# A change to a kernel

A Trainium2 kernel in raw Bass. Each change is traced through the code before it is run; then its result is given, and at the end why.

## The inputs

The reference program's inputs, by name, type and shape:

~~~text
x: float32 [4, 1024, 512]
ctx_1024: float32 [4, 64, 512]
fside_Bx16xSxS2_0: float32 [4, 16, 1024, 64]
L0_xattn_wq: float32 [512, 1024]
L0_xattn_bq: float32 [1024]
L0_xattn_wk: float32 [512, 1024]
L0_xattn_bk: float32 [1024]
L0_xattn_wv: float32 [512, 1024]
L0_xattn_bv: float32 [1024]
L0_xattn_wo: float32 [1024, 512]
L0_xattn_bo: float32 [512]
L0_xattn_ln_g: float32 [512]
L0_xattn_ln_b: float32 [512]
L1_xattn_ln1_g: float32 [512]
L1_xattn_ln1_b: float32 [512]
L1_xattn_ln2_g: float32 [512]
L1_xattn_ln2_b: float32 [512]
L1_xattn_ln3_g: float32 [512]
L1_xattn_ln3_b: float32 [512]
L1_xattn_a1_wq: float32 [512, 512]
L1_xattn_a1_wk: float32 [512, 512]
L1_xattn_a1_wv: float32 [512, 512]
L1_xattn_a1_wo: float32 [512, 512]
L1_xattn_a1_bo: float32 [512]
L1_xattn_a2_wq: float32 [512, 512]
L1_xattn_a2_wk: float32 [512, 512]
L1_xattn_a2_wv: float32 [512, 512]
L1_xattn_a2_wo: float32 [512, 512]
L1_xattn_a2_bo: float32 [512]
L1_xattn_ff_w1: float32 [512, 4096]
L1_xattn_ff_b1: float32 [4096]
L1_xattn_ff_w2: float32 [2048, 512]
L1_xattn_ff_b2: float32 [512]
L1_xattn_d_q1: float32 [1]
L1_xattn_d_k1: float32 [1]
L1_xattn_d_v1: float32 [1]
L1_xattn_d_w1: float32 [1]
L1_xattn_d_q2: float32 [1]
L1_xattn_d_k2: float32 [1]
L1_xattn_d_v2: float32 [1]
L1_xattn_d_w2: float32 [1]
~~~

## The kernel

This version passes the check below. Parts that the changes do not touch are left out, as marked.

~~~python
from contextlib import ExitStack
import concourse.bass as bass
from concourse import mybir
F32 = mybir.dt.float32
F32R = mybir.dt.float32r
BF16 = mybir.dt.bfloat16
FP16 = mybir.dt.float16
ALU = mybir.AluOpType
ACT = mybir.ActivationFunctionType
AX = mybir.AxisListType.X
P = 128
B, S, D = 4, 1024, 512
SC = 64
H = 16
DK0, DH = 64, 32
CH = 512
NC = S // CH
NT = CH // P
KT = D // P
PAIRS = H // 2
HG = H // 4
FF = 2048
FT = FF // P
KEYT = S // P
UNITS = HG * NT * 4
CHUNKS = B * NC
STEPS0 = 2 * NT
ROUND = 12582912.0
HALF = 1024.0
EPS0, EPS1 = 1e-6, 1e-5
Q_LOW, Q_HIGH = -128.0, 127.0
W_HIGH = 255.0
F_ORDER = ("g0", "a0", "g1", "d0", "a1", "g2", "d1", "a2", "g3", "d2", "a3", "d3")
F_STEPS = [(g[0], int(g[1]), i) for g in F_ORDER for i in range(4)]
F_AT = {step: k for k, step in enumerate(F_STEPS)}
NF = len(F_STEPS)
PIECES = 2 * len(F_ORDER)
F_RING = 3
PIECE_END = [4 * (v // 2) + (3 if F_ORDER[v // 2][0] == "d" else 2 * (v % 2) + 1) for v in range(PIECES)]
LAG_T = 5
A_SLOTS = 18
A_TAIL = 12
S_SLOTS = UNITS + LAG_T + 2
M_SLOTS = 23
class Plan:
    def __init__(self, ends, late=range(0)):
        self.ends = ends
        self.late = late
def host_quarters(in_A, in_S, m_slots):
# ... lines 50 to 56 stand in the diff
    for s in range(M_SLOTS):
        ends.append(first + 4 * in_S + 4 * sum(1 for m in m_slots if m <= s))
# ... lines 59 to 65 stand in the diff
def host_plan(n):
    return FROM_A if begins_in_A(n) else FROM_S
def steps_ending(plan, i):
    if not 0 <= i < len(plan.ends):
        return range(0)
    return range(plan.ends[i - 1] // 4 if i else 0, plan.ends[i] // 4)
LAG_HIGH, LAG_LOW, LAG_KEEP = 2, 3, 4
def steps_due(plan, lag, i):
    def ended(i):
        last = max(j - (lag if j in plan.late else 1) for j in range(i - lag, i + 1))
        last = min(last, len(plan.ends) - 1)
        return plan.ends[last] // 4 if last >= 0 else 0
    return range(ended(i - 1), ended(i))
def pieces_due(plan, lag, i):
    return [v + F_RING for k in steps_due(plan, lag, i) for v in range(PIECES - F_RING) if PIECE_END[v] == k]
def piece_order():
    slot, nth, last, count, latest = {}, {}, {}, [0] * 4, [None] * 4
# ... lines 83 to 89 stand in the diff
            slot[n, v], nth[n, v], last[n, v] = i, count[i], latest[i]
            latest[i] = (n, v)
    return slot, nth, last, {key: after for after, key in last.items() if key is not None}
MIXED = ("M0", "N0", "M1", "N1")
FIRST = [(0, "q1"), (0, "k1"), (0, "v1")]
def split_on_chip(key):
    return key[1] in MIXED or key in FIRST
def block_order():
    order, slot = [], {}
    for b in range(B):
        first = [(NC * b + c, name) for c in range(NC) for name in ("M0", "N0", "M1", "N1", "q1", "k1", "v1")]
        later = [(NC * b + c, name) for c in range(NC) for name in ("o1", "q2", "o2")]
        for i, key in enumerate(first):
            slot[key] = (1, 0, 2)[i % 3]
        for key in later:
            slot[key] = 1 if key[1] == "q2" else 0
        order += first + later
    landed, count = {}, [0] * 3
    for key in order:
        count[slot[key]] += 16 if split_on_chip(key) else 32
        landed[key] = count[slot[key]]
    return order, slot, landed
BLOCKS, SLOT, LANDED = block_order()
PIECE_SLOT, PIECE_NTH, PIECE_LAST, PIECE_NEXT = piece_order()
KEPT = {"q1": 0, "k1": 1, "v1": 2, "o1": 3, "q2": 4, "o2": 5}
PREP = ["o1", "q2", "o2"]
PREP_IN = {0: ["o1"], 1: ["q2", "o2"]}
def mixed_row(key):
    n, name = key
    return (0 if name[0] == "M" else 8) + B * int(name[1]) + n // NC
def occupant_before(key):
    same = [k for k in BLOCKS[:BLOCKS.index(key)] if SLOT[k] == SLOT[key]]
    return same[-1] if same else None
def bank_fills():
    first = [("ctxT", i) for i in range(2)] + [("k0", q) for q in range(4)]
    first += [("wqT", m) for m in range(PAIRS)] + [("crow", q, h) for q in range(4) for h in range(2)]
    first += [("M", 0, j, q, h) for j in range(KT) for q in range(2) for h in range(2)] + [("v0", q) for q in range(4)]
    first += [("M", 1, j, q, h) for j in range(KT) for q in range(2) for h in range(2)]
    first += [("N", m, g, h) for m in range(PAIRS) for g in range(2) for h in range(2)]
    first += [("k2", i) for i in range(2)] + [("v2", i) for i in range(2)]
    fills = [(*key, n % 8) for n, key in enumerate(first)]
    for b in range(B):
        for n in range(NC * b, NC * b + NC):
            fills += [("xT", n, k, 2 + k) for k in range(KT)]
            for i in range(STEPS0):
                fills += [("s0", n, i, 0), ("p0T", n, i, 1)]
            fills += [("o0", n, t, 2 + t) for t in range(NT)]
            fills += [("h1T", n, k, k) for k in range(KT)]
            fills += [("q1", n, m, (4, 5, 0, 1)[m]) for m in range(HG)]
            fills += [("k1", n, m, 2 + m) for m in range(HG)]
            fills += [("v1", n, t, t) for t in range(NT)]
        for n in range(NC * b, NC * b + NC):
            fills += [("s1", n, u, 2 * ((u + n) % 2)) for u in range(UNITS)]
            fills += [("p1T", n, u, 4) for u in range(UNITS)]
            fills += [("a1", n, hg, 5) for hg in range(HG)]
            fills += [("o1", n, t, t % 2) for t in range(NT)]
            fills += [("h2T", n, k, 2 + k) for k in range(KT)]
            fills += [("q2", n, m, m) for m in range(HG)]
            for t in range(NT):
                fills += [("s2", n, t, (4, 2)[t % 2]), ("p2T", n, t, 0), ("a2", n, t, 1)]
            fills += [("o2", n, t, (4, 5, 2, 3)[t]) for t in range(NT)]
            fills += [("h3T", n, k, ((0, 1, 4, 5), (4, 5, 0, 1))[n % NC][k]) for k in range(KT)]
    for n in range(CHUNKS):
        fills += [("f", n, k, 6 + k % 2) for k in range(NF)]
    place, count = {}, [0] * 8
    for *key, bank in fills:
        place[tuple(key)] = (bank, count[bank])
        count[bank] += 1
    return place
FILL = bank_fills()
ORDER = {key: n for n, key in enumerate(FILL)}
EARLY_CONSTS = ("L0_xattn_bk", "L0_xattn_bq", "L0_xattn_bv")
N_CONST = 6 + 7 + 8
SPLITS = ["k0a", "k0b", "v0a", "v0b", "o0a", "o0b", "k2", "v2"]
RAWS = ["k0a", "k0b", "q0a", "q0b", "v0a", "v0b", "o0a", "o0b", "k2", "v2"]
N_RAW = 3
SPLIT_END = {"k0a": ("k0", 1), "k0b": ("k0", 3), "v0a": ("v0", 1), "v0b": ("v0", 3), "o0a": ("N", 3, 1, 1),
             "o0b": ("N", 7, 1, 1), "k2": ("k2", 1), "v2": ("v2", 1)}
GROUPS = [("M", half, j) for half in range(2) for j in range(KT)] + [("N", m) for m in range(PAIRS)]
GROUP_DMAS = {"M": 1, "N": 4}
# ... lines 170 to 176 left out
def build(nc, a, out):
    ctx = ExitStack()
    with ctx:
# ... lines 180 to 241 left out
        q1.append(sb("q1_odd", [P, HG, CH], BF16))
        k1.append(sb("k1_odd", [P, HG, CH], BF16))
# ... lines 244 to 257 left out
        (_, mixed2) = scope([("pad_mixed2", [P, 4, 512], F32), ("mixed2", [P, 4, 512], F32)])
        fw_hi, fw_lo = [], []
        unsplit = scope([(f"unsplit{i}", [P, 1024], F32) for i in range(2 * F_RING)])[1::2]
        for i in range(F_RING):
            fw_hi.append(sb(f"fw_hi{i}", [P, 1024], F32R))
            fw_lo.append(sb(f"fw_lo{i}", [P, 1024], F32R))
        fw_hi.append(fourth[0])
        fw_lo.append(fourth[1])
# ... lines 266 to 364 left out
        def wait_filled(eng, key):
            i, n = FILL[key]
            eng.wait_ge(filled[i], n + 1)
# ... lines 368 to 392 left out
        def first_in_S(n):
            return NC * A_SLOTS if begins_in_A(n - 1) else 0
# ... lines 395 to 419 left out
        def _(sp):
# ... lines 421 to 465 left out
            for name in ("q0b", "v0a", "v0b", "o0a", "o0b"):
                load_raw(name)
            wait_emptied(sp, ("crow", 3, 1))
            sp.dma_start(crows.rearrange("b p n -> p b n"), crow_all[:]).then_inc(small_stored.sem, 16)
            for j in range(KT):
                store_rows_M(0, j)
            load_raw("k2")
            for j in range(KT):
                store_rows_M(1, j)
            load_raw("v2")
            for m in range(4):
                store_rows_N(m)
            for m in range(4, PAIRS):
                store_rows_N(m)
            sp.wait_ge(kv2_rounded.sem, kv2_rounded.at(("k2", 1)))
            sp.dma_start(k2s, k2q[:]).then_inc(small_stored.sem, 16)
            sp.wait_ge(kv2_rounded.sem, kv2_rounded.at(("v2", 1)))
            sp.dma_start(v2s.rearrange("(g p) d -> p g d", p=P), v2q[:]).then_inc(small_stored.sem, 16)
            for i in range(STAGED):
                wait_group_stored(sp, len(GROUPS) - STAGED + i)
            sp.wait_ge(small_stored.sem, small_stored.at("v2s"))
            def load_block(key):
                n, name = key
                last = occupant_before(key)
                if last is not None:
                    wait_block_used(sp, last)
                if last in FIRST:
                    sp.wait_ge(block_kept[last], 32)
                if name == "q2":
                    wait_filled(sp, ("a1", n, HG - 1))
                if SLOT[key] == 2 and n >= NC:
                    wait_filled(sp, ("f", NC * (n // NC) - 2, NF - 1))
                if name in PREP:
                    wait_prep_kept(sp, name)
                s = SLOT[key]
                if name in MIXED:
                    sp.dma_start(w_mixed[s][:].rearrange("p k n -> p (k n)"), mixed[mixed_row(key)]).then_inc(w_loaded[s], 16)
                elif key in FIRST:
                    sp.dma_start(w_mixed[s][:], source(name)).then_inc(w_loaded[s], 16)
                else:
                    sp.dma_start(flat(w_hi[s]), kept[KEPT[name], 0]).then_inc(w_loaded[s], 16)
                    sp.dma_start(flat(w_lo[s]), kept[KEPT[name], 1]).then_inc(w_loaded[s], 16)
            def keep_block(key):
                s = SLOT[key]
                sp.wait_ge(block_lo_done.sem, block_lo_done.at((*key, 3)))
                sp.dma_start(kept[KEPT[key[1]], 0], flat(w_hi[s])).then_inc(block_kept[key], 16)
                sp.dma_start(kept[KEPT[key[1]], 1], flat(w_lo[s])).then_inc(block_kept[key], 16)
            def load_piece(n, v):
                r = PIECE_SLOT[n, v]
                if PIECE_LAST[n, v] is not None:
                    before, piece = PIECE_LAST[n, v]
                    wait_filled(sp, ("f", before, PIECE_END[piece]))
                if n == 0:
                    if v >= F_RING:
                        wait_piece_kept(sp, v - F_RING)
                    w, row, col = SOURCE[F_ORDER[v // 2]]
                    if F_ORDER[v // 2][0] == "d":
                        src = a[w][row + 256 * (v % 2):row + 256 * (v % 2) + 256, :]
                    else:
                        src = a[w][:, col + 256 * (v % 2):col + 256 * (v % 2) + 256]
                    n_cols = src.shape[1]
                    sp.dma_start(unsplit[r][:].rearrange("p (k n) -> p k n", n=n_cols),
                                 src.rearrange("(k p) n -> p k n", p=P)).then_inc(raw_piece_loaded[r].sem, 16)
                    return
                if r == F_RING:
                    wait_filled(sp, ("a1", n, HG - 1))
                if n == 1 and v >= PIECES - F_RING:
                    wait_piece_kept(sp, v)
                sp.dma_start(fw_hi[r][:].bitcast(F32), pieces[v, 0]).then_inc(f_loaded[r], 16)
                sp.dma_start(fw_lo[r][:].bitcast(F32), pieces[v, 1]).then_inc(f_loaded[r], 16)
            def keep_piece(v):
                r = PIECE_SLOT[0, v]
                sp.wait_ge(piece_lo_done.sem, piece_lo_done.at(v))
                sp.dma_start(pieces[v, 0], fw_hi[r][:].bitcast(F32)).then_inc(piece_kept[r].sem, 16)
                sp.dma_start(pieces[v, 1], fw_lo[r][:].bitcast(F32)).then_inc(piece_kept[r].sem, 16)
            def feed(n, plan, i):
                if n == 0:
                    for v in pieces_due(plan, LAG_KEEP, i):
                        keep_piece(v)
                for k in steps_ending(plan, i):
                    for v in range(PIECES):
                        after = PIECE_NEXT.get((n, v))
                        if PIECE_END[v] == k and after is not None:
                            if not (begins_in_A(after[0]) and after[1] in (0, 8, 9)):
                                load_piece(*after)
            def load_x(n):
                i = n % 3
                if n >= 3:
                    sp.wait_ge(out_stored[i].sem, out_stored[i].at(n - 3))
                b, c = divmod(n, NC)
                sp.dma_start(x[:, i * NT:i * NT + NT, :],
                             a["x"][b, c * CH:(c + 1) * CH, :].rearrange("(t p) d -> p t d", p=P)).then_inc(x_loaded[i].sem, 16)
            def load_fbias(n, i):
                number = n * STEPS0 + i
                b, c = divmod(n, NC)
                half, t = divmod(i, NT)
                if i >= 3:
                    wait_emptied(sp, ("s0", n, i - 3))
                elif c > 0:
                    wait_emptied(sp, ("s0", n - 1, i - 3 + STEPS0))
                elif n > 0:
                    wait_filled(sp, ("a2", n - 1, NT - 1))
                q = c * CH + t * P
                sp.dma_start(fbias[number % 3][:], a["fside"][b, 8 * half:8 * half + 8, q:q + P, :].rearrange("h p s -> p h s")
                             ).then_inc(fbias_loaded[number % 3], 16)
            def load_batch(b):
                if b > 0:
                    wait_filled(sp, ("a2", NC * b - 1, NT - 1))
                sp.dma_start(crow[:], crows[b]).then_inc(batch_loaded.sem, 16)
                for h in range(4):
                    sp.dma_start(k2[32 * h:32 * h + 32, :, SC * h:SC * h + SC], k2s[32 * h:32 * h + 32, :, b * SC:b * SC + SC]
                                 ).then_inc(batch_loaded.sem, 16)
                for h in range(2):
                    src = v2s[b * SC:b * SC + SC, :].rearrange("s (m h d) -> h s m d", h=2, d=DH)[h]
                    sp.dma_start(v2[64 * h:64 * h + 64, :, DH * h:DH * h + DH], src).then_inc(batch_loaded.sem, 16)
            def load_prep(name):
                p = PREP.index(name)
                if p > 0:
                    sp.wait_ge(prep_lo_done.sem, prep_lo_done.at(PREP[p - 1]))
                sp.dma_start(prep_raw[:], source(name)).then_inc(prep_loaded.sem, 16)
            def keep_prep(name):
                sp.wait_ge(prep_lo_done.sem, prep_lo_done.at(name))
                for part, t in enumerate((prep_hi, prep_lo)):
                    sp.dma_start(kept[KEPT[name], part], flat(t)).then_inc(prep_kept, 16)
            def cross(n):
                b, c = divmod(n, NC)
                if n == 0:
                    load_x(0)
                    load_block((0, "M0"))
                    load_batch(0)
                    for i in range(3):
                        load_fbias(n, i)
                    load_block((0, "N0"))
                    load_block((0, "M1"))
                if c == 0:
                    load_x(n + 1)
                if n < NC:
                    load_prep(PREP_IN[n][0])
                for i in range(3, 7):
                    load_fbias(n, i)
                load_block((n, "N1"))
                load_fbias(n, 7)
                load_block((n, "q1"))
                load_block((n, "k1"))
                load_block((n, "v1"))
                if n == 0:
                    for key in FIRST:
                        keep_block(key)
                if n < NC:
                    keep_prep(PREP_IN[n][0])
                    if n == 1:
                        load_prep(PREP_IN[n][1])
                else:
                    for s in range(A_SLOTS):
                        feed(NC * b - 1, FROM_A, A_SLOTS * c + s)
                if c == 0:
                    for i in range(3):
                        load_fbias(n + 1, i)
                    load_block((n + 1, "M0"))
                    load_block((n + 1, "N0"))
# ... lines 626 to 632 stand in the diff
                if c == NC - 1:
                    wait_block_used(sp, (n, "k1"))
                    sp.wait_ge(rounded.sem, rounded.at(("q1", n, 3)))
                    turn_queries(n - 1)
            def turn_queries(n):
                for h in range(2):
                    sp.dma_start(q1_turned[64 * h:64 * h + 64, :, :], q1[n % NC][64 - 64 * h:128 - 64 * h, :, :]
                                 ).then_inc(q1_turned_loaded.sem, 16)
            def self_attention(n):
                load_block((n, "o1"))
                for s in range(S_SLOTS):
                    if s == 8 and n % NC == NC - 1 and n + 1 < CHUNKS:
                        load_x(n + 1)
                    if n >= 1:
                        feed(n - 1, host_plan(n - 1), first_in_S(n) + s)
                load_block((n, "q2"))
            def middle(n):
                last_of_batch = n % NC == NC - 1
                if n == 0:
                    for v in range(F_RING):
                        load_piece(0, v)
                for s in range(M_SLOTS):
                    if n >= 1:
                        feed(n - 1, host_plan(n - 1), first_in_M(n) + s)
                    if s == 2 and begins_in_A(n):
                        load_piece(n, 0)
                    if n == 0 and s == 8:
                        for v in range(F_RING):
                            keep_piece(v)
                    if s == 4:
                        load_block((n, "o2"))
                    if s == 12 and not last_of_batch:
                        wait_block_used(sp, (n, "q2"))
                        turn_queries(n + 1)
                    if s == 10 and last_of_batch and n + 1 < CHUNKS:
                        load_block((n + 1, "M0"))
                    if s == 18 and last_of_batch and n + 1 < CHUNKS:
                        load_batch(n // NC + 1)
                        for i in range(3):
                            load_fbias(n + 1, i)
                    if s == 19 and last_of_batch and n + 1 < CHUNKS:
                        load_block((n + 1, "N0"))
                if n >= 1:
                    store_out(n - 1)
                if last_of_batch and n + 1 < CHUNKS:
                    load_block((n + 1, "M1"))
            def store_out(n):
                b, c = divmod(n, NC)
                wait_emptied(sp, ("f", n, NF - 2))
                wait_emptied(sp, ("f", n, NF - 1))
                sp.dma_start(out[b, c * CH:(c + 1) * CH, :].rearrange("(t p) d -> p t d", p=P),
                             x[:, n % 3 * NT:n % 3 * NT + NT, :]).then_inc(out_stored[n % 3].sem, 16)
            for b in range(B):
                for n in range(NC * b, NC * b + NC):
                    cross(n)
                for n in range(NC * b, NC * b + NC):
                    self_attention(n)
                    middle(n)
            for k in range(NF):
                feed(CHUNKS - 1, ALONE, k)
            store_out(CHUNKS - 1)
            for n in range(CHUNKS - 3, CHUNKS):
                sp.wait_ge(out_stored[n % 3].sem, out_stored[n % 3].at(n))
        @block.gpsimd
        def _(pool):
            pool.memset(ident[:], 0.0).then_inc(ident_ready, 1)
            pool.memset(mhalf[:], -0.5).then_inc(ident_ready, 1)
            pool.wait_ge(ident_ready, 2)
            pool.affine_select(out=ident[:], in_=ident[:], compare_op=ALU.not_equal, fill=1.0, base=0,
                               pattern=[[-1, P]], channel_multiplier=1).then_inc(ident_ready, 1)
            for i, name in enumerate(SPLITS):
                pool.wait_ge(split_hi_done.sem, split_hi_done.at(name))
                r = RAWS.index(name) % N_RAW
                pool.tensor_tensor(ps_lo[i % 2][:], raw[r][:], ps_hi[i % 2][:].bitcast(F32), ALU.subtract
                                   ).then_inc(split_done.sem, 1)
            def prep_low(name):
                pool.wait_ge(prep_hi_done.sem, prep_hi_done.at(name))
                pool.tensor_tensor(prep_lo[:], prep_raw[:], prep_hi[:].bitcast(F32), ALU.subtract
                                   ).then_inc(prep_lo_done.sem, 1)
            def block_low(key, ks):
# ... lines 713 to 736 left out
            def cross(n):
                def host(s):
                    if n >= NC:
                        feed(NC * (n // NC) - 1, FROM_A, A_SLOTS * (n % NC) + s)
# ... lines 741 to 769 left out
                host(A_TAIL - 1)
                for t in range(NT):
# ... lines 772 to 775 left out
                    host(A_TAIL + t)
                host(A_TAIL + NT)
                host(A_TAIL + NT + 1)
# ... lines 779 to 870 left out
        def _(act):
# ... lines 872 to 999 left out
            def cross(n):
                def host(s):
                    if n >= NC:
                        feed(NC * (n // NC) - 1, FROM_A, A_SLOTS * (n % NC) + s)
# ... lines 1004 to 1032 left out
                for s in range(A_TAIL - 1, A_TAIL + NT):
                    host(s)
                norm_T("h1T", n, "L1_xattn_ln1_g", "L1_xattn_ln1_b", ht_hi)
                host(A_TAIL + NT)
                host(A_TAIL + NT + 1)
# ... lines 1038 to 1104 left out
        def _(dve):
# ... lines 1106 to 1212 left out
            def residual_variance(kind, j, n, t, eps):
                residual((kind, n, t), xs(n, t))
                wait_emptied(dve, (kind, n, t))
                variance(j, n, t, eps)
            def normalise(j, n, t):
                dve.wait_ge(rstd_ready.sem, rstd_ready.at((j, n, t)))
                dve.tensor_scalar(z[:, t, :], xs(n, t), mv[:, t, 0:1], rstd[:, t:t + 1],
                                  ALU.subtract, ALU.mult).then_inc(z_ready.sem, 1)
            def low_T(kind, n, hi, lo):
                for k in range(KT):
                    key = (kind, n, k)
                    dve.wait_ge(hi_done.sem, hi_done.at(key))
                    emptied_bank(lo_part(lo[:, k, :], bank(bank_of(key)), hi[:, k, :]), key)
            def feed(n, plan, i):
                for k in steps_due(plan, 1, i):
                    kind, j, m = F_STEPS[k]
                    key = ("f", n, k)
                    if kind == "a":
                        dve.wait_ge(gelu_done.sem, gelu_done.at((n, j)))
                        wait_filled(dve, key)
                        emptied_bank(dve.scalar_tensor_tensor(gate[:, m, :], bank(bank_of(key)),
                                                              cols["L1_xattn_ff_b1"][:, 4 * j + m:4 * j + m + 1],
                                                              gate[:, m, :], ALU.add, ALU.mult), key)
                    if kind == "d":
                        if j == 0 and m == 0:
                            dve.wait_ge(bias_added.sem, bias_added.at(("ff_b2", n)))
                        residual(key, xs(n, m))
            def cross(n):
                def host(s):
                    if n >= NC:
                        feed(NC * (n // NC) - 1, FROM_A, A_SLOTS * (n % NC) + s)
                host(0)
                for k in range(KT):
                    key = ("xT", n, k)
                    dve.wait_ge(xhi_done.sem, xhi_done.at((n, k)))
                    emptied_bank(lo_part(ht_lo[:, k, :], bank(bank_of(key)), ht_hi[:, k, :]), key)
                for i in range(STEPS0 + 2):
                    if i < STEPS0:
                        number = n * STEPS0 + i
                        key = ("s0", n, i)
                        e = e0[i % 4][:]
                        dve.wait_ge(fbias_ready.sem, fbias_ready.at((n, i)))
                        wait_filled(dve, key)
                        emptied_bank(dve.scalar_tensor_tensor(e.rearrange("p h s -> p (h s)"),
                                                              fbias[number % 3][:].rearrange("p h s -> p (h s)"), 2.0,
                                                              bank(0), ALU.mult, ALU.add), key)
                        wait_emptied(dve, key)
                        link(dve.tensor_reduce(mx[i % 2][:, 0:8], e, AX, ALU.max))
                        landed()
                        top = mx[i % 2][:, 0:8].rearrange("p (g o) -> p g o", o=1).broadcast_to((P, 8, SC))
                        dve.tensor_tensor(e, e, top, ALU.subtract).then_inc(s0_ready.sem, 1)
                    m = i - 1
                    if 0 <= m < STEPS0:
                        dve.wait_ge(e0_done.sem, e0_done.at((n, m)))
                        if m >= 2:
                            dve.wait_ge(p0_ready.sem, p0_ready.at((n, m - 2)))
                        link(dve.tensor_reduce(rs[m % 2][:, 0:8], e0[m % 4][:], AX, ALU.add))
                        landed()
                        dve.reciprocal(rr[m % 2][:, 0:8], rs[m % 2][:, 0:8]).then_inc(sum0_ready.sem, 1)
                    m = i - 2
                    if m >= 0:
                        dve.wait_ge(phi_done.sem, phi_done.at((n, m)))
                        emptied_bank(lo_part(p0_lo[m % 2][:], bank(1), p0_hi[m % 2][:]), ("p0T", n, m))
                    host(1 + i)
                host(A_TAIL - 1)
                dve.wait_ge(bias_added.sem, bias_added.at(("bo", n)))
                for t in range(NT):
                    host(A_TAIL + t)
                    residual_variance("o0", 0, n, t, EPS0)
                    if t >= 1:
                        normalise(1, n, t - 1)
                    xt = xs(n, t)
                    dve.wait_ge(rstd_ready.sem, rstd_ready.at((0, n, t)))
                    link(dve.scalar_tensor_tensor(xt, xt, mv[:, t, 0:1], rows["L0_xattn_ln_g"][:], ALU.subtract, ALU.mult))
                    landed()
                    link(dve.scalar_tensor_tensor(xt, xt, rstd[:, t:t + 1], rows["L0_xattn_ln_b"][:], ALU.mult, ALU.add))
                    landed()
                    variance(1, n, t, EPS1)
                normalise(1, n, NT - 1)
                low_T("h1T", n, ht_hi, ht_lo)
# ... lines 1293 to 1299 stand in the diff
                    if n % NC == 0:
                        quantise(("k1", n, m), k1[n % NC][:, m, :])
                    else:
                        quantise_turned(("k1", n, m), k1[n % NC][:, m, :])
                for t in range(NT):
                    quantise(("v1", n, t), v1[:, n % NC * NT + t, :])
            def weighted_low(n, hg):
                key = ("a1", n, hg)
                dve.wait_ge(hi_done.sem, hi_done.at(key))
                emptied_bank(lo_part(ht_lo[:, hg, :], bank(bank_of(key)), ht_hi[:, hg, :]), key)
            def self_attention(n):
                for s in range(S_SLOTS):
                    if s < UNITS:
                        wait_filled(dve, ("s1", n, s))
                        i = bank_of(("s1", n, s))
                        dve.tensor_reduce(mx1[:, s % 4:s % 4 + 1], psum[:, i:i + 2, :].rearrange("p i n -> p (i n)"),
                                          AX, ALU.max).then_inc(maxed1.sem, 1)
                    if s >= 2 and s % 2 == 0 and s <= UNITS:
                        g = s // 2 - 1
                        at = slice(2 * (g % 4), 2 * (g % 4) + 2)
                        wait_emptied(dve, ("s1", n, 2 * g + 1))
                        link(dve.tensor_scalar(den1[:, at], sum1[:, at], delta[:, 3:4], None, ALU.mult))
                        landed()
                        dve.reciprocal(rec1[:, at], den1[:, at]).then_inc(rec_ready.sem, 1)
                    u = s - LAG_T
                    if 0 <= u < UNITS:
                        key = ("p1T", n, u)
                        wait_filled(dve, key)
                        if u % 4 == 0 and u >= 8:
                            g = u // 4 - 2
                            if g % 4 == 3:
                                wait_filled(dve, ("a1", n, g // 4))
                            else:
                                dve.wait_ge(w1T_used.sem, w1T_used.at((n, g)))
                        emptied_bank(dve.tensor_scalar(w1T[u % 8][:].rearrange("p k q -> p (k q)"),
                                                       bank(bank_of(key)).bitcast(FP16), -HALF, W_HIGH, ALU.add, ALU.min), key)
                    hg, at = divmod(s - LAG_T - 19, 16)
                    if hg >= 0 and at == 0:
                        weighted_low(n, hg)
                    if n >= 1:
                        feed(n - 1, host_plan(n - 1), first_in_S(n) + s)
                weighted_low(n, HG - 1)
            def middle(n):
                def host(s):
                    if n >= 1:
                        feed(n - 1, host_plan(n - 1), first_in_M(n) + s)
                dve.wait_ge(bias_added.sem, bias_added.at(("a1_bo", n)))
                for s in range(NT + 2):
                    host(s)
                    if s < NT:
                        residual_variance("o1", 2, n, s, EPS1)
                    if 1 <= s <= NT:
                        normalise(2, n, s - 1)
                for m in range(HG):
                    host(NT + 2 + m)
                    if m == 0:
                        low_T("h2T", n, ht_hi, ht_lo)
                    quantise(("q2", n, m), q2T[:, m, :])
                for s in range(2 * NT + 1):
                    host(2 * NT + 2 + s)
                    if s < NT:
                        key = ("s2", n, s)
                        i = bank_of(key)
                        wait_filled(dve, key)
                        sc = psum[:, i:i + 2, :].rearrange("p i (h s) -> p (i h) s", s=SC)
                        link(dve.tensor_reduce(mx[s % 2][:], sc, AX, ALU.max))
                        landed()
                        top = mx[s % 2][:].rearrange("p (h o) -> p h o", o=1).broadcast_to((P, H, SC))
                        emptied_bank(dve.tensor_tensor(e2[s][:], sc, top, ALU.subtract), key)
                    t = s - 1
                    if 0 <= t < NT:
                        dve.wait_ge(e2_done.sem, e2_done.at((n, t)))
                        link(dve.tensor_reduce(rs[t][:], e2[t][:], AX, ALU.add))
                        landed()
                        link(dve.tensor_scalar(rs[t][:], rs[t][:], delta[:, 7:8], None, ALU.mult))
                        landed()
                        dve.reciprocal(rr[t][:], rs[t][:]).then_inc(sum2_ready.sem, 1)
                    t = s - 3
                    if 0 <= t < NT:
                        key = ("p2T", n, t)
# ... lines 1380 to 1409 left out
        def _(pe):
# ... lines 1411 to 1563 left out
            def feed(n, plan, i):
                for quarter in range(plan.ends[i - 1] if i else 0, plan.ends[i]):
# ... lines 1566 to 1599 left out
            def cross(n):
                def host(s):
                    if n >= NC:
                        feed(NC * (n // NC) - 1, FROM_A, A_SLOTS * (n % NC) + s)
# ... lines 1604 to 1642 left out
                for t in range(NT):
                    host(A_TAIL + t)
# ... lines 1645 to 1800 left out
~~~

## The check

Each version is built for the chip and then run in the instruction-level simulator with its race detector on. The run must end, and the outputs must be finite and agree with the reference within bounds. A version can fail by a data race, a semaphore race, a deadlock, NaN or inf, wrong values, a read of memory that it has not written, or a refusal by the build. The simulator fills memory that was never written with NaN and refuses most reads of bytes that still belong to an earlier tile.

## Change 1, to the kernel above

~~~diff
--- before.py
+++ after.py
@@ -50,7 +50,7 @@
     ends = []
     for c in range(NC if in_A else 0):
         for s in range(A_SLOTS):
-            ends.append(4 * in_A * c + (4 if s < A_TAIL else (12, 19, 26, 32)[min(s - A_TAIL, 3)]))
+            ends.append(4 * in_A * c + (4 if s < A_TAIL else (7, 10, 13, 16)[min(s - A_TAIL, 3)]))
     first, start = 4 * NC * in_A, len(ends)
     for s in range(S_SLOTS):
         ends.append(min(first + 4 * in_S, first + 4 * in_S * (s + 1) // (S_SLOTS - 1)))
@@ -59,7 +59,8 @@
     assert ends[-1] == 4 * NF
     return Plan(ends, range(start, start + S_SLOTS))
 FROM_S = host_quarters(0, 28, [s for s in range(M_SLOTS) if s not in (16, 21, 22)])
-FROM_A = host_quarters(8, 18, (0, 1, 2, 3, 4, 6, 10, 11, 12, 13, 15, 17, 19, 21))
+IN_A = 4
+FROM_A = host_quarters(IN_A, 24, (0, 1, 2, 3, 4, 6, 8, 10, 11, 12, 12, 13, 15, 17, 19, 21))
 ALONE = Plan([4 * (k + 1) for k in range(NF)])
 def begins_in_A(n):
     return n % NC == NC - 1 and n < CHUNKS - 1
@@ -83,7 +84,7 @@
     for n in range(CHUNKS):
         for v in range(PIECES):
             if begins_in_A(n):
-                i = (3, 2)[v % 2] if v < 8 else (v - 8) % 3
+                i = (3, 2)[v % 2] if v < IN_A else (v - IN_A) % 3
             else:
                 i = (v + 1) % 3
             count[i] += n > 0
@@ -626,7 +627,7 @@
                     load_block((n + 1, "M1"))
                 elif n > NC:
                     wait_filled(sp, ("q1", n, 3))
-                    for v in (8, 9):
+                    for v in (IN_A, IN_A + 1):
                         load_piece(NC * b - 1, v)
                 if n == 1:
                     keep_prep(PREP_IN[n][1])
@@ -1293,7 +1294,7 @@
                 host(A_TAIL + NT)
                 host(A_TAIL + NT + 1)
                 if n % NC == NC - 1 and n > NC:
-                    wait_filled(dve, ("f", NC * (n // NC) - 1, PIECE_END[6]))
+                    wait_filled(dve, ("f", NC * (n // NC) - 1, PIECE_END[IN_A - 2]))
                 for m in range(HG):
                     quantise(("q1", n, m), q1[n % NC][:, m, :])
                 for m in range(HG):
~~~

### Trace

1. The hunks, in order.
 - Plan A tail quarters become 7, 10, 13, 16 (was 12, 19, 26, 32).
 - `FROM_A` uses `IN_A = 4`, 24 steps in S, and a 16-entry M tuple with 12 twice.
 - `piece_order` changes at v = 4 instead of 8: slots for `fw_hi`, `fw_lo` and the counts of `f_loaded`.
 - SP `cross` loads pieces 4 and 5 late, instead of 8 and 9.
 - DVE waits `PIECE_END[2]` instead of `PIECE_END[6]` before quantising `q1`.

2. Does the plan still add up? A gives 16 quarters per chunk, so `first` = 4*2*4 = 32. S adds 96, reaching 128. M adds 4*16 = 64, reaching 192 = 4*48, and the assert holds. In A the ends run 4 (s 0 to 11), 7, 10, 13, 16, 16, 16, then 20 and so on to 32. Chunk 2 ends steps 0 to 3, and chunk 3 ends steps 4 to 7. Closed by the sum.

3. Which pieces do those eight steps need? `PIECE_END` begins 1, 3, 5, 7 for v = 0 to 3 (g0, a0). Their slots are 3, 2, 3, 2. So A uses only slots 3 and 2, and the last slot-3 piece is v = 2. `PIECE_END[IN_A - 2]` = `PIECE_END[2]` = 5, which comes in chunk 3's tail. The DVE wait stands after `host(A_TAIL + NT + 1)`, by which point step 7 has been handed over. This wait matches the new split.

4. Where do the new pieces land? For chunk 1, v = 4, 5, 6, 7, 8, 9 go to slots 0, 1, 2, 0, 1, 2. Chunk 0 uses `(v + 1) % 3`, so its last pieces are v = 23 in slot 0, 21 in slot 1 and 22 in slot 2. Hence `PIECE_NEXT[0, 23]` is (1, 4) and `PIECE_NEXT[0, 21]` is (1, 5).

5. Are (1, 4) and (1, 5) held back by SP's feed? The unchanged line is `if not (begins_in_A(after[0]) and after[1] in (0, 8, 9)):`. It still names 8 and 9. `begins_in_A(1)` is true, but 4 and 5 are not in the tuple, so feed loads them. `PIECE_END[21]` = 43 and `PIECE_END[23]` = 47; both are in chunk 0's last steps, hosted by `middle(1)`. The DMAs go out there, after waits on f(0, 43) and f(0, 47).

6. What else writes slots 0 and 1 then? In `block_order`, block slot 2 holds M1 and k1 of the even chunk, then N0 and q1 of the odd one. `mixed2` is a scope of 8 KiB pad plus 8 KiB, printed just before `fw_hi0`, `fw_lo0`, `fw_hi1`, `fw_lo1` of 4 KiB each. The body of `scope` is left out. The guard `SLOT[key] == 2 and n >= NC` waits for f of chunk `NC * (n // NC) - 2`, which indicates that block slot 2 shares those bytes. If so, `mixed2` lies over slot 1.

7. Follow the end of `middle(1)`: `load_block((2, "M1"))` waits for the previous slot-2 block to be used and for f(0, 47). Neither waits on `f_loaded`. The M1 DMA and the DMA of (1, 5) then write the same bytes with nothing between them. Both being on SP's queue does not order them: the Trainium skill's DMA page says data descriptors of one queue may finish writing out of order, and only the completion semaphore orders two DMAs.

8. Does the finding depend on the hidden overlay? In `cross(3)` SP runs `for v in (IN_A, IN_A + 1)` and calls `load_piece(1, 4)` again. Its printed wait is f(0, 47), already met before the first load. The second DMA rewrites `fw_hi[0]` and `fw_lo[0]` without a wait on `f_loaded[0]`. That is a duplicate write.

9. What of pieces 8 and 9? Feed skips them and `cross` no longer loads them. In slot 1 the second load of piece 5 makes up the count that piece 8 lacks, so a wait can be met by the wrong increment. In slot 2 nothing replaces piece 9, and piece 12 is fed only after piece 9's step ends. PE's wait lines are left out, but a count on `f_loaded[2]` could never be met. This stop would come in `self_attention(2)` or later.

10. The plan arithmetic and the DVE wait hold. The stale `(0, 8, 9)` gives unordered DMA writes from the end of `middle(1)` and, even without the overlay, duplicate loads in `cross(3)`. The semaphore confusion and starvation of piece 9 belong to the later steps from 8 on. The forecast is a data race first, with a hang as the runner-up.

Verdict before the run: it fails with a data race (chance of passing: 3 in 100).

### Result

The version failed with a data race.

~~~text
RaceCondition: Single-core race (core 0)
WRITE(mixed2) without proper synchronization with prior op WRITE(fw_lo1) that updates f_loaded1 to 32, but this WRITE only waited on f_loaded1 >= 0. Both are SDMA packets (numbered per (queue, engine) ring, over the whole run, in the order their producers registered them): prior is packets on HWDGE queue of SP (qSPDynamicHW) engines 0,1,2,3,4,5,6,7,8,9,10,11,12,13,14,15 (#228 on engine 0); current is packets on HWDGE queue of SP (qSPDynamicHW) engines 0,1,2,3,4,5,6,7,8,9,10,11,12,13,14,15 (#245 on engine 0): same ring (engine 0), but no packet from #228 up to (not including) #245 carries DMB o [cut]
Prior Instruction I-448 :  SP DMACopy out=[dt.float32@fw_lo1_set:[[1024, 128], [1, 1024]]] in=[dt.float32@pieces_set+1441792:[[1024, 128], [1, 1024]]] queue=qSPDynamicHW mode=Copy oob_is_err=True cce_op=AluOpType.bypass single_packet=False ant_dge_precooked=True  update:S[f_loaded1]+=16
Current Instruction I-476 :  SP DMACopy wait:S[filled7]>=35 out=[dt.float32@mixed2_set:[[2048, 128], [1, 2048]]] in=[dt.float32@mixed_set+1310720:[[2048, 128], [1, 2048]]] queue=qSPDynamicHW mode=Copy oob_is_err=True cce_op=AluOpType.bypass single_packet=False ant_dge_precooked=True  update:S[w_loaded2]+=16
~~~

## Trying a fix

Steps 5 and 7 found this. The prior write, pieces offset 1441792 = 11 * 131072, is the low part of (1, 5); the current write, mixed offset 1310720 = 5 * 262144, is (2, "M1"). The skip tuple must name 0, `IN_A` and `IN_A + 1`.

~~~diff
--- before.py
+++ after.py
@@ -548,5 +548,5 @@
                         after = PIECE_NEXT.get((n, v))
                         if PIECE_END[v] == k and after is not None:
-                            if not (begins_in_A(after[0]) and after[1] in (0, 8, 9)):
+                            if not (begins_in_A(after[0]) and after[1] in (0, IN_A, IN_A + 1)):
                                 load_piece(*after)
             def load_x(n):
~~~

Pieces 4 and 5 now load once, in `cross` behind the wait on q1, while 8 and 9 go to feed, so each slot gets one load per counted piece. Piece 6 follows piece 3 in slot 2, outside the likely overlay. What remains is hidden: gate buffers held across a different step boundary, waits in left-out lines, and the two steps in M slot 12. The printed lags suit them, so a pass is likely. Chance of passing: 86 in 100.

The patched version passed the check.

The run confirms the one-line repair in the simulator; the patched version was not run on a chip. It cures the fault: `feed` leaves pieces 4 and 5 to `cross` and loads 8 and 9. It adds no wait and gives up nothing of the change, only the early load that the stale tuple caused. No other printed site still names 8 and 9 for this hand-over. The forecast's doubts about gate buffers and left-out waits were guesses, and the pass shows no fault there.

## Why change 1 failed

The rule that decides the case is on the Trainium skill's DMA page: one queue does not order the writes of two DMAs; the completion semaphore does. The M1 load waits for a matmul fill, which says nothing about a piece still landing. A run on a chip could go wrong too: M1 could be mixed with piece data; this was not run. Before the change, 8 and 9 matched the order, the skip and the late load.

The trace in hindsight. The forecast was right. Steps 5 and 7 decided it, and both hold.

Step 6 inferred the overlay, since the body of `scope` is left out; the message's pair of buffers settles it. The duplicate loads of step 8 follow from printed lines, but the run stopped before them. Step 9's starvation of piece 9 rests partly on PE's left-out waits and stays likely, not run. The patched version has neither.

To carry over. When a literal index that marks a hand-over between two loaders becomes a named constant, check every site that skips, orders or loads by it. A missed skip can send a DMA early into bytes that another buffer shares.
